# First raw-Bass version of layer norm, cross-attention and top-k routed FFN, software-pipelined over 128 batches on five engines

A Trainium2 kernel in raw Bass, reviewed for correctness before it was run.

## The reference

~~~python
import numpy as np
import jax
import jax.numpy as jnp
def _softmax(x, axis=-1):
    return jax.nn.softmax(x, axis=axis)
def _gelu(x):
    return jax.nn.gelu(x, approximate=True)
def _silu(x):
    return jax.nn.silu(x)
def _sigmoid(x):
    return jax.nn.sigmoid(x)
def _layernorm(x, axis=-1, eps=1e-05):
    m = jnp.mean(x, axis=axis, keepdims=True)
    v = jnp.var(x, axis=axis, keepdims=True)
    return (x - m) / jnp.sqrt(v + eps)
def _scatter_add(tgt, idx, src, axis=0):
    return tgt.at[idx].add(src)
def _segment_sum(src, seg, n):
    return jax.ops.segment_sum(src, seg, n)
kernel_name = 'mk_xattn_ffn_d1_seqx_r4_ac5f2b'
def setup_inputs(seed: int=0):
    np.random.seed(seed)
    _w = jnp.asarray
    def _rec_inputs():
        import jax
        import jax.numpy as jnp
        _rk = jax.random.key(seed)
        x = -0.0002928 + 1 * jax.random.normal(jax.random.fold_in(_rk, 1), (128, 128, 256), jnp.float32)
        _lenS = 128 - jax.random.randint(jax.random.fold_in(_rk, 7), (128,), 0, max(1, 128 // 4) + 1, jnp.int32)
        _lenS2 = 128 - jax.random.randint(jax.random.fold_in(_rk, 8), (128,), 0, max(1, 128 // 4) + 1, jnp.int32)
        _ctx_1024P = jax.random.normal(jax.random.fold_in(_rk, 11), (128, 16, 256), jnp.float32)
        _ctx_1024c = jax.random.dirichlet(jax.random.fold_in(_rk, 511), 0.3 * jnp.ones((16,), jnp.float32), (128, 128))
        _ctx_1024t = jnp.einsum('bsk,bkd->bsd', _ctx_1024c, _ctx_1024P)
        _ctx_1024t = _ctx_1024t * jax.lax.rsqrt(jnp.mean(jnp.square(_ctx_1024t)) + 1e-12) * 0.953939
        ctx_1024 = -1.39393e-06 + 0.999914 * (_ctx_1024t + 0.3 * jax.random.normal(jax.random.fold_in(_rk, 611), (128, 128, 256), jnp.float32))
        return (x, ctx_1024)
    x, ctx_1024 = _rec_inputs()
    def _L0_xattn_setup():
        import jax, jax.numpy as jnp
        import numpy as np
        import math
        B, T, E, H = (2, 512, 256, 16)
        D = E // H
        key = jax.random.key(seed)
        ks = jax.random.split(key, 8)
        s = 1.0 / math.sqrt(E)
        return {'input': jax.random.normal(ks[0], (B, T, E), jnp.float32), 'encoded_features': jax.random.normal(ks[1], (B, T, E), jnp.float32), 'Wq': jax.random.normal(ks[2], (E, E), jnp.float32) * s, 'bq': jnp.zeros((E,), jnp.float32), 'Wkv': jax.random.normal(ks[3], (E, 2 * E), jnp.float32) * s, 'bkv': jnp.zeros((2 * E,), jnp.float32), 'Wo': jax.random.normal(ks[4], (E, E), jnp.float32) * s, 'bo': jnp.zeros((E,), jnp.float32)}
    _L0_xattn_all = _L0_xattn_setup()
    _L0_xattn_in = {k: v for k, v in _L0_xattn_all.items() if k in ('Wq', 'bq', 'Wkv', 'bkv', 'Wo', 'bo')}
    del _L0_xattn_all
    def _L0_ffn_setup():
        import jax, jax.numpy as jnp
        import numpy as np
        CAPACITY_RATIO = 0.75
        key = jax.random.key(seed)
        k1, k2, k3 = jax.random.split(key, 3)
        B, L, D = (4, 2048, 256)
        x = jax.random.normal(k1, (B, L, D), dtype=jnp.float32)
        w_router = jax.random.normal(k2, (D,), dtype=jnp.float32) * 0.02
        w_block = jax.random.normal(k3, (D, D), dtype=jnp.float32) * 0.02
        return {'x': x, 'w_router': w_router, 'w_block': w_block}
    _L0_ffn_all = _L0_ffn_setup()
    _L0_ffn_in = {k: v for k, v in _L0_ffn_all.items() if k in ('w_router', 'w_block')}
    del _L0_ffn_all
    return {'x': x, 'ctx_1024': ctx_1024, 'L0_xattn_Wq': _L0_xattn_in['Wq'], 'L0_xattn_bq': _L0_xattn_in['bq'], 'L0_xattn_Wkv': _L0_xattn_in['Wkv'], 'L0_xattn_bkv': _L0_xattn_in['bkv'], 'L0_xattn_Wo': _L0_xattn_in['Wo'], 'L0_xattn_bo': _L0_xattn_in['bo'], 'L0_ffn_w_router': _L0_ffn_in['w_router'], 'L0_ffn_w_block': _L0_ffn_in['w_block']}
def reference(x, ctx_1024, L0_xattn_Wq, L0_xattn_bq, L0_xattn_Wkv, L0_xattn_bkv, L0_xattn_Wo, L0_xattn_bo, L0_ffn_w_router, L0_ffn_w_block):
    import jax
    import jax.numpy as jnp
    def _L0_xattn_ref(input, encoded_features, Wq, bq, Wkv, bkv, Wo, bo):
        import jax, jax.numpy as jnp
        import numpy as np
        import math
        B, T, E, H = (2, 512, 256, 16)
        D = E // H
        b, tq, _ = input.shape
        tk = encoded_features.shape[1]
        q = (input @ Wq + bq).reshape(b, tq, H, D).transpose(0, 2, 1, 3)
        kv = (encoded_features @ Wkv + bkv).reshape(b, tk, 2, H, D).transpose(2, 0, 3, 1, 4)
        k, v = (kv[0], kv[1])
        scores = jnp.einsum('bhqd,bhkd->bhqk', q, k) / math.sqrt(D)
        attn = jax.nn.softmax(scores, axis=2)
        out = jnp.einsum('bhqk,bhkd->bhqd', attn, v)
        out = out.transpose(0, 2, 1, 3).reshape(b, tq, H * D)
        return out @ Wo + bo
    def _L0_ffn_ref(x, w_router, w_block):
        import jax, jax.numpy as jnp
        import numpy as np
        CAPACITY_RATIO = 0.75
        B, L, D = x.shape
        k = max(1, int(L * CAPACITY_RATIO))
        scores = jnp.einsum('bld,d->bl', x, w_router)
        _, top_idx = jax.lax.top_k(scores, k)
        selected = jnp.take_along_axis(x, top_idx[:, :, None], axis=1)
        processed = jax.nn.gelu(jnp.einsum('bkd,de->bke', selected, w_block))
        batch_idx = jnp.arange(B)[:, None]
        out = x.at[batch_idx, top_idx].set(processed)
        return out
    x = x + _L0_xattn_ref(_layernorm(x, axis=-1), ctx_1024, L0_xattn_Wq, L0_xattn_bq, L0_xattn_Wkv, L0_xattn_bkv, L0_xattn_Wo, L0_xattn_bo)
    x = x + _L0_ffn_ref(_layernorm(x, axis=-1), L0_ffn_w_router, L0_ffn_w_block)
    return x
_drawn_inputs = setup_inputs
def setup_inputs(seed=0):
    import zlib
    import numpy as np
    out = dict(_drawn_inputs(seed))
    spreads = {'L0_xattn_bq': (0.0, 0.1), 'L0_xattn_bkv': (0.0, 0.1), 'L0_xattn_bo': (0.0, 0.1)}
    factors = {}
    for name, (base, spread) in spreads.items():
        noise = np.random.default_rng([zlib.crc32(name.encode()), seed]).standard_normal(out[name].shape)
        drawn = base * np.exp(spread * noise) if base else spread * noise
        out[name] = jnp.asarray(drawn.astype(out[name].dtype))
    for name, factor in factors.items():
        out[name] = (out[name] * factor).astype(out[name].dtype)
    return out
~~~

## The kernel

A first version; none has passed the check yet.

The kernel streams 128 batches through a hand-synchronised pipeline: layer norm, attention with the softmax taken over queries, residual, second layer norm, router scores, and a gated GELU block. Projections run as three float32r products of high and low halves, to get close to fp32 accuracy. Scores are held with keys on partitions, so the softmax is a free-axis reduction and its reciprocal is folded into V. The 32 lowest router scores of each batch are dropped with four rounds of `max` and `match_replace` over groups of eight batches, and the result is x1 + y + keep·(gelu − y).

~~~python
from contextlib import ExitStack
import concourse.bass as bass
from concourse import mybir
def cross_attention_routed_ffn(
    nc: bass.Bass,
    x: bass.AP,
    ctx_in: bass.AP,
    w_q: bass.AP,
    b_q: bass.AP,
    w_kv: bass.AP,
    b_kv: bass.AP,
    w_o: bass.AP,
    b_o: bass.AP,
    w_router: bass.AP,
    w_block: bass.AP,
    out: bass.AP,
):
    f32 = mybir.dt.float32
    f32r = mybir.dt.float32r
    ALU = mybir.AluOpType
    ACT = mybir.ActivationFunctionType
    AX = mybir.AxisListType
    B, T, E = x.shape
    H = 16
    D = E // H
    P = 128
    C = E // P
    J = 4
    KEEP = int(T * 0.75)
    DROP = T - KEEP
    EPS = 1e-5
    LOWEST = -3.4028234663852886e38
    SCALE = 1.0 / D ** 0.5
    assert T == P and E == C * P and B % 16 == 0 and DROP % 8 == 0
    BODY = 16
    GROUP = 8
    ZW = E + 2
    ctx = ExitStack()
    with ctx:
        def sb(name, shape, dt=f32):
            return ctx.enter_context(nc.sbuf_tensor(name, shape, dt))
        def sem(name):
            return ctx.enter_context(nc.semaphore(name))
        x_sb = sb("x_sb", [P, 8, E])
        c_sb = sb("c_sb", [P, 8, E])
        xb_sb = sb("xb_sb", [P, 8, E])
        xhat = sb("xhat", [P, 2, E])
        t_hi = sb("t_hi", [P, 4, 2, C, 2 * T], f32r)
        t_lo = sb("t_lo", [P, 4, 2, C, 2 * T], f32r)
        q_raw = sb("q_raw", [P, C, 2, T])
        q_eo = sb("q_eo", [P, 2, C, 2, 2, T])
        k_sb = sb("k_sb", [P, 2, C, 2 * T])
        v_sb = sb("v_sb", [P, 2, E])
        v_pad = sb("v_pad", [P, 2, H // 2, 2, 2 * D])
        e_sb = sb("e_sb", [P, 2, J, C, 2, T])
        o_hi = sb("o_hi", [P, 2, E], f32r)
        o_lo = sb("o_lo", [P, 2, E], f32r)
        x1_sb = sb("x1_sb", [P, 4, E])
        y_sb = sb("y_sb", [P, 16, E])
        y_hi = sb("y_hi", [P, 2, E], f32r)
        y_lo = sb("y_lo", [P, 2, E], f32r)
        z_sb = sb("z_sb", [P, 16, ZW])
        s_sb = sb("s_sb", [P, 16, E])
        w_hi = {n: sb(f"w_{n}_hi", [P, C, ZW if n == "z" else E], f32r) for n in "qkvoz"}
        w_lo = {n: sb(f"w_{n}_lo", [P, C, ZW if n == "z" else E], f32r) for n in "qkvoz"}
        bq_sb = sb("bq_sb", [P, C])
        bk_sb = sb("bk_sb", [P, C])
        bv_sb = sb("bv_sb", [P, E])
        bo_sb = sb("bo_sb", [P, E])
        ident = sb("ident", [P, P])
        head_mask = sb("head_mask", [P, 2])
        eps_sb = sb("eps_sb", [P, 1])
        minus_half = sb("minus_half", [P, 1])
        st1 = sb("st1", [P, 2, 6])
        mv1 = sb("mv1", [P, 4, 2])
        ve1 = sb("ve1", [P, 4])
        rstd1 = sb("rstd1", [P, 4])
        st2 = sb("st2", [P, 2, 6])
        mv2 = sb("mv2", [P, 4, 2])
        ve2 = sb("ve2", [P, 4])
        rstd2 = sb("rstd2", [P, 4])
        neg_max = sb("neg_max", [P, 2, H])
        sums = sb("sums", [P, 2, H])
        recip = sb("recip", [P, 2, H])
        fence_sb = sb("fence_sb", [1, 1])
        cand = sb("cand", [GROUP, T])
        top8 = sb("top8", [GROUP, 8])
        keep_row = sb("keep_row", [GROUP, T])
        keep_col = sb("keep_col", [P, 2, GROUP])
        raw = e_sb[:, :, :, :, :, :].rearrange("p a b c d e -> p (a b c d e)")
        raw_w, at = {}, 0
        for n in "qkvoz":
            width = ZW if n == "z" else E
            raw_w[n] = raw[:, at:at + C * width].rearrange("p (c e) -> p c e", c=C)
            at += C * width
        ps_s = ctx.enter_context(nc.psum_tensor("ps_s", [P, J, C, 2, T], f32))
        ps_a = ctx.enter_context(nc.psum_tensor("ps_a", [P, 512], f32))
        ps_y = ctx.enter_context(nc.psum_tensor("ps_y", [P, 512], f32))
        ps_t = ctx.enter_context(nc.psum_tensor("ps_t", [P, 512], f32))
        ps_q = ctx.enter_context(nc.psum_tensor("ps_q", [P, 512], f32))
        x_in = [sem(f"x_in{i}") for i in range(8)]
        c_in = [sem(f"c_in{i}") for i in range(8)]
        stored = [sem(f"stored{i}") for i in range(4)]
        w_in = sem("w_in")
        const_ready = sem("const_ready")
        mask_step = sem("mask_step")
        v_pad_zero = sem("v_pad_zero")
        parity_ready = sem("parity_ready")
        head_mask_ready = sem("head_mask_ready")
        w_hi_ready = sem("w_hi_ready")
        w_lo_ready = sem("w_lo_ready")
        st1_ready, mv1_ready, ve1_ready, rstd1_ready = sem("st1_r"), sem("mv1_r"), sem("ve1_r"), sem("rstd1_r")
        st2_ready, mv2_ready, ve2_ready, rstd2_ready = sem("st2_r"), sem("mv2_r"), sem("ve2_r"), sem("rstd2_r")
        xhat_ready = sem("xhat_ready")
        xb_ready = sem("xb_ready")
        t_mm = sem("t_mm")
        t_hi_ready = sem("t_hi_ready")
        t_lo_ready = sem("t_lo_ready")
        q_mm = sem("q_mm")
        q_raw_ready = sem("q_raw_ready")
        q_eo_ready = sem("q_eo_ready")
        k_mm = sem("k_mm")
        k_ready = sem("k_ready")
        s_mm = [sem(f"s_mm{j}") for j in range(J)]
        max_ready = [sem(f"max_ready{j}") for j in range(3)]
        exp_ready = [sem(f"exp_ready{j}") for j in range(J)]
        sum01_ready = sem("sum01_ready")
        recip_ready = sem("recip_ready")
        v_mm = sem("v_mm")
        v_ready = sem("v_ready")
        v_pad_ready = sem("v_pad_ready")
        a_mm = sem("a_mm")
        o_hi_ready = sem("o_hi_ready")
        o_lo_ready = sem("o_lo_ready")
        o_mm = sem("o_mm")
        x1_ready = sem("x1_ready")
        y_ready = sem("y_ready")
        y_mm = sem("y_mm")
        y_hi_ready = sem("y_hi_ready")
        y_lo_ready = sem("y_lo_ready")
        z_mm = sem("z_mm")
        z_ready = sem("z_ready")
        s_ready = sem("s_ready")
        gelu_ready = sem("gelu_ready")
        d_ready = sem("d_ready")
        score_mm = sem("score_mm")
        cand_ready = sem("cand_ready")
        top_found = sem("top_found")
        top_dropped = sem("top_dropped")
        keep_row_ready = sem("keep_row_ready")
        keep_mm = sem("keep_mm")
        keep_col_ready = sem("keep_col_ready")
        final_ready = sem("final_ready")
        block = ctx.enter_context(nc.Block())
        class Slot:
            def __init__(self, eng, i, u, values):
                self.eng, self.i, self.u, self.values = eng, i, u, values
            def has(self, lag, count=1):
                if not isinstance(self.i, int):
                    return True
                b = BODY * self.i + self.u + lag
                return 0 <= b and b + count <= B
            def rows(self, dram, lag, count):
                b = self.u + lag
                view = dram.rearrange("(n b) t e -> n t b e", b=BODY)
                return view[self.i + b // BODY, :, b % BODY:b % BODY + count, :]
            def wait(self, semaphore, lag):
                k = self.u + lag + 1
                self.wait_value(semaphore, k)
            def wait_value(self, semaphore, k):
                if isinstance(self.i, int):
                    if BODY * self.i + k > 0:
                        self.eng.wait_ge(semaphore, min(BODY * self.i + k, B))
                    return
                assert BODY + k > 0
                if k not in self.values:
                    self.values[k] = self.eng.snap(self.i * BODY + k)
                self.eng.wait_ge(semaphore, self.values[k])
            def wait_dma(self, sems, lag, per):
                b = self.u + lag
                semaphore = sems[(b // per) % len(sems)]
                self.wait_value(semaphore, 16 * (b // 16) + 16)
        def run(eng, slot, first, last):
            n = B // BODY
            for u in range(first, BODY):
                slot(Slot(eng, 0, u, {}))
            with eng.Fori(1, n - 1) as i:
                values = {}
                for u in range(BODY):
                    slot(Slot(eng, i, u, values))
            for u in range(last - (n - 1) * BODY):
                slot(Slot(eng, n - 1, u, {}))
        def group_at(s, phase, lag):
            return s.u % GROUP == phase and s.has(-lag, GROUP)
        FIRST, LAST = -6, B + 10
        @block.sync
        def _(sp):
            for n, src in (("q", w_q), ("k", w_kv[:, 0:E]), ("v", w_kv[:, E:2 * E]), ("o", w_o)):
                sp.dma_start(raw_w[n], src.rearrange("(c p) e -> p c e", p=P)).then_inc(w_in, 16)
            sp.dma_start(raw_w["z"][:, :, 0:E], w_block.rearrange("(c p) e -> p c e", p=P)).then_inc(w_in, 16)
            with nc.allow_non_contiguous_dma(reason="vectors of 256 elements, once"):
                sp.dma_start(raw_w["z"][:, :, E:E + 1], w_router.rearrange("(c p a) -> p c a", p=P, a=1)).then_inc(w_in, 16)
                sp.dma_start(bq_sb[:, :], b_q.rearrange("(c p) -> p c", p=P)).then_inc(w_in, 16)
                sp.dma_start(bk_sb[:, :], b_kv[0:E].rearrange("(c p) -> p c", p=P)).then_inc(w_in, 16)
            sp.dma_start(bv_sb[:, :], b_kv[E:2 * E].rearrange("(a e) -> a e", a=1).to_broadcast([P, E])).then_inc(w_in, 16)
            sp.dma_start(bo_sb[:, :], b_o.rearrange("(a e) -> a e", a=1).to_broadcast([P, E])).then_inc(w_in, 16)
            def slot(s):
                if s.u % 2 == 0 and s.has(10):
                    s.wait(xhat_ready, 3)
                    s.wait(xb_ready, 3)
                    s.wait(t_mm, 3)
                    r = (s.u + 10) % 8
                    n = ((s.u + 10) // 2) % 8
                    sp.dma_start(x_sb[:, r:r + 2, :], s.rows(x, 10, 2)).then_inc(x_in[n], 16)
                    sp.dma_start(c_sb[:, r:r + 2, :], s.rows(ctx_in, 10, 2)).then_inc(c_in[n], 16)
                for phase, lag in ((0, 16), (2, 14)):
                    if s.u % GROUP == phase and s.has(-lag, 4):
                        s.wait(final_ready, 3 - lag)
                        r = (s.u - lag) % 16
                        sp.dma_start(s.rows(out, -lag, 4),
                                     s_sb[:, r:r + 4, :]).then_inc(stored[(r // 4) % 4], 16)
            run(sp, slot, -10, LAST + 3)
            for n in range(4):
                sp.wait_ge(stored[n], B)
        @block.tensor
        def _(pe):
            pe.wait_ge(const_ready, 1)
            pe.wait_ge(w_hi_ready, 1)
            pe.wait_ge(w_lo_ready, 1)
            def three_terms(dst, lhs, rhs):
                terms = [(a, b) for a, b in ((0, 0), (1, 0), (0, 1))]
                for c in range(C):
                    for n, (a, b) in enumerate(terms):
                        last = nc.tensor.matmul(dst, lhs(a, c), rhs(b, c), start=(c == 0 and n == 0),
                                                stop=(c == C - 1 and n == len(terms) - 1))
                return last
            def slot(s):
                u = s.u
                if s.has(0):
                    r2, h = (u // 2) % 2, u % 2
                    if u % 2 == 0:
                        s.wait(q_eo_ready, 1)
                        s.wait(k_ready, 1)
                    for c in range(C):
                        for j in range(J):
                            if c == 0:
                                s.wait(exp_ready[j], -1)
                            rows = slice(32 * j, 32 * j + 32)
                            mm = nc.tensor.matmul(ps_s[:, j, c, :, :], k_sb[rows, r2, c, h * T:(h + 1) * T],
                                                  q_eo[rows, r2, c, h, :, :], start=True, stop=True)
                            if c == C - 1:
                                mm.then_inc(s_mm[j], 1)
                if s.has(-1):
                    r = (u - 1) % 2
                    s.wait(v_pad_ready, -1)
                    s.wait(x1_ready, -2)
                    for c in range(C):
                        for par in range(2):
                            for j in range(J):
                                mm = nc.tensor.matmul(ps_a[32 * j:32 * j + 32, c * T:(c + 1) * T],
                                                      v_pad[:, r, c * J + j, par, :], e_sb[:, r, j, c, par, :],
                                                      start=(par == 0), stop=(par == 1))
                    mm.then_inc(a_mm, 1)
                if s.has(-2):
                    s.wait(y_ready, -2)
                    s.wait(v_ready, -1)
                    for c in range(C):
                        mm = nc.tensor.transpose(ps_y[:, c * T:(c + 1) * T], y_sb[:, (u - 2) % 16, c * P:(c + 1) * P], ident[:, :])
                    mm.then_inc(y_mm, 1)
                if s.has(4):
                    s.wait(xhat_ready, 4)
                    if u % 2 == 0:
                        s.wait_dma(c_in, 4, 2)
                    s.wait(z_ready, -3)
                    for kind in range(2):
                        for c in range(C):
                            src = (xhat[:, (u + 4) % 2, c * P:(c + 1) * P] if kind == 0
                                   else c_sb[:, (u + 4) % 8, c * P:(c + 1) * P])
                            n = kind * C + c
                            mm = nc.tensor.transpose(ps_t[:, n * T:(n + 1) * T], src, ident[:, :])
                    mm.then_inc(t_mm, 1)
                kind, lag = (0, 2) if u % 2 == 0 else (1, 1)
                if s.has(lag):
                    pair = ((u + lag) // 2) % 4
                    if kind == 0:
                        s.wait(t_lo_ready, 3)
                        s.wait(k_ready, 1)
                        if group_at(s, 6, 14):
                            s.wait(keep_col_ready, -7)
                    else:
                        s.wait(q_raw_ready, 2)
                        if group_at(s, 3, 11):
                            s.wait(cand_ready, -4)
                    w = "qk"[kind]
                    for m in range(C):
                        mm = three_terms(ps_q[:, m * 2 * T:(m + 1) * 2 * T],
                                         lambda a, c: (w_hi, w_lo)[a][w][:, c, m * P:(m + 1) * P],
                                         lambda a, c: (t_hi, t_lo)[a][:, pair, kind, c, :])
                    mm.then_inc((q_mm, k_mm)[kind], 2)
                if s.has(0):
                    s.wait(y_lo_ready, -2)
                    pair, h = (u // 2) % 4, u % 2
                    three_terms(ps_y[:, 0:E],
                                lambda a, c: (t_hi, t_lo)[a][:, pair, 1, c, h * T:(h + 1) * T],
                                lambda a, c: (w_hi, w_lo)[a]["v"][:, c, :]).then_inc(v_mm, 1)
                if s.has(-1):
                    s.wait(o_lo_ready, -1)
                    three_terms(ps_a[:, 0:E],
                                lambda a, c: (o_hi, o_lo)[a][:, (u - 1) % 2, c * T:(c + 1) * T],
                                lambda a, c: (w_hi, w_lo)[a]["o"][:, c, :]).then_inc(o_mm, 1)
                if s.has(-2):
                    s.wait(y_lo_ready, -2)
                    s.wait(t_lo_ready, 4)
                    three_terms(ps_t[:, 0:ZW],
                                lambda a, c: (y_hi, y_lo)[a][:, (u - 2) % 2, c * T:(c + 1) * T],
                                lambda a, c: (w_hi, w_lo)[a]["z"][:, c, :]).then_inc(z_mm, 1)
                if group_at(s, 2, 10):
                    s.wait(z_ready, -3)
                    s.wait(q_raw_ready, 3)
                    s.wait(keep_col_ready, -11)
                    r = (u - 10) % 16
                    nc.tensor.transpose(ps_q[0:GROUP, 0:T], z_sb[:, r:r + GROUP, E], ident[:, :]).then_inc(score_mm, 8)
                if group_at(s, 5, 13):
                    s.wait(keep_row_ready, -6)
                    s.wait(k_ready, 2)
                    nc.tensor.transpose(ps_q[:, 0:GROUP], keep_row[:, :], ident[0:GROUP, 0:GROUP]).then_inc(keep_mm, 8)
            run(pe, slot, FIRST, LAST)
        @block.scalar
        def _(act):
            act.wait_ge(w_in, 160)
            act.wait_ge(const_ready, 1)
            for n in "qkvoz":
                last = nc.scalar.copy(w_hi[n][:, :, :], raw_w[n])
            last.then_inc(w_hi_ready, 1)
            act.wait_ge(w_lo_ready, 1)
            def exps(s, j):
                r = s.u % 2
                s.wait(max_ready[min(j, 2)], 0)
                if j == 0:
                    s.wait(a_mm, -2)
                for c in range(C):
                    for par in range(2):
                        h = c * 2 * J + 2 * j + par
                        extra = {} if j < 2 else {"accum_out": sums[:, r, h:h + 1]}
                        last = nc.scalar.activation(e_sb[:, r, j, c, par, :], ps_s[:, j, c, par, :], ACT.Exp,
                                                    bias=neg_max[:, r, h:h + 1], **extra)
                last.then_inc(exp_ready[j], 1)
            def slot(s):
                u = s.u
                if s.has(0):
                    exps(s, 0)
                if s.has(-1):
                    s.wait(a_mm, -1)
                    s.wait(o_mm, -3)
                    nc.scalar.copy(o_hi[:, (u - 1) % 2, :], ps_a[:, 0:E]).then_inc(o_hi_ready, 1)
                if s.has(-2):
                    s.wait(y_mm, -2)
                    s.wait(z_mm, -4)
                    nc.scalar.copy(y_hi[:, (u - 2) % 2, :], ps_y[:, 0:E]).then_inc(y_hi_ready, 1)
                if s.has(0):
                    exps(s, 1)
                if s.has(4):
                    s.wait(t_mm, 4)
                    s.wait(v_mm, -4)
                    pair, h = ((u + 4) // 2) % 4, u % 2
                    nc.scalar.copy(t_hi[:, pair, :, :, h * T:(h + 1) * T].rearrange("p k c t -> p (k c) t"),
                                   ps_t[:, :].rearrange("p (n t) -> p n t", t=T)).then_inc(t_hi_ready, 1)
                if s.has(0):
                    exps(s, 2)
                if u % 2 == 1 and s.has(1):
                    s.wait(k_mm, 2)
                    s.wait(s_mm[J - 1], -2)
                    for c in range(C):
                        last = nc.scalar.activation(k_sb[:, ((u + 1) // 2) % 2, c, :], ps_q[:, c * 2 * T:(c + 1) * 2 * T],
                                                    ACT.Identity, bias=bk_sb[:, c:c + 1])
                    last.then_inc(k_ready, 2)
                if s.has(0):
                    exps(s, 3)
                if s.has(-2):
                    s.wait(z_mm, -2)
                    s.wait(final_ready, -16)
                    nc.scalar.copy(z_sb[:, (u - 2) % 16, :], ps_t[:, 0:ZW]).then_inc(z_ready, 1)
                for phase, lag in ((2, 10), (3, 7)):
                    if s.u % GROUP == phase and s.has(-lag, 4):
                        s.wait(z_ready, 3 - lag)
                        r = (u - lag) % 16
                        z = z_sb[:, r:r + 4, 0:E]
                        nc.scalar.activation(z, z, ACT.Gelu_apprx_tanh).then_inc(gelu_ready, 4)
            run(act, slot, FIRST, LAST)
        @block.vector
        def _(dve):
            nc.vector.memset(v_pad[:, :, :, :, :], 0.0).then_inc(v_pad_zero, 1)
            dve.wait_ge(const_ready, 1)
            nc.vector.tensor_reduce(head_mask[:, :], ident[:, :].rearrange("p (g q d) -> p q g d", q=2, d=D), AX.XY,
                                    ALU.add).then_inc(parity_ready, 1)
            dve.wait_ge(parity_ready, 1)
            nc.vector.tensor_scalar(head_mask[:, :], head_mask[:, :], SCALE, None, ALU.mult).then_inc(head_mask_ready, 1)
            dve.wait_ge(w_hi_ready, 1)
            for n in "qkvoz":
                last = nc.vector.tensor_tensor(w_lo[n][:, :, :], raw_w[n], w_hi[n][:, :, :].bitcast(f32), ALU.subtract)
            last.then_inc(w_lo_ready, 1)
            def slot(s):
                u = s.u
                if group_at(s, 3, 11):
                    s.wait(score_mm, -4)
                    nc.vector.tensor_scalar(cand[:, :], ps_q[0:GROUP, 0:T][:, ::-1], -1.0, None, ALU.mult).then_inc(cand_ready, 8)
                if s.has(-1):
                    s.wait(exp_ready[3], -1)
                    s.wait(sum01_ready, -1)
                    nc.vector.reciprocal(recip[:, (u - 1) % 2, :], sums[:, (u - 1) % 2, :]).then_inc(recip_ready, 1)
                if s.has(-2):
                    r = (u - 2) % 4
                    s.wait(rstd2_ready, -2)
                    s.wait(d_ready, -16)
                    nc.vector.tensor_scalar(y_sb[:, (u - 2) % 16, :], x1_sb[:, r, :], mv2[:, r, 0:1], rstd2[:, r:r + 1],
                                            ALU.subtract, ALU.mult).then_inc(y_ready, 1)
                if s.has(6):
                    if u % 2 == 0:
                        s.wait_dma(x_in, 6, 2)
                    nc.vector.bn_stats(st1[:, u % 2, :], x_sb[:, (u + 6) % 8, :]).then_inc(st1_ready, 1)
                if s.has(0):
                    for n, (j0, j1) in enumerate(((0, 1), (1, 2), (2, 4))):
                        s.wait(s_mm[j1 - 1], 0)
                        dst = neg_max[:, u % 2, :].rearrange("p (c j q) -> p j c q", c=C, j=J)[:, j0:j1, :, :]
                        src = ps_s[:, j0:j1, :, :, :]
                        if j1 - j0 == 1:
                            dst, src = dst[:, 0, :, :], src[:, 0, :, :, :]
                        nc.vector.tensor_reduce(dst, src, AX.X, ALU.max, negate=True).then_inc(max_ready[n], 1)
                if s.has(-1):
                    s.wait(o_hi_ready, -1)
                    nc.vector.tensor_tensor(o_lo[:, (u - 1) % 2, :], ps_a[:, 0:E], o_hi[:, (u - 1) % 2, :].bitcast(f32),
                                            ALU.subtract).then_inc(o_lo_ready, 1)
                if s.has(-2):
                    s.wait(y_hi_ready, -2)
                    nc.vector.tensor_tensor(y_lo[:, u % 2, :], ps_y[:, 0:E], y_hi[:, u % 2, :].bitcast(f32),
                                            ALU.subtract).then_inc(y_lo_ready, 1)
                if s.has(4):
                    pair, h = ((u + 4) // 2) % 4, u % 2
                    s.wait(t_hi_ready, 4)
                    part = (slice(None), pair, slice(None), slice(None), slice(h * T, (h + 1) * T))
                    nc.vector.tensor_tensor(t_lo[part].rearrange("p k c t -> p (k c) t"),
                                            ps_t[:, :].rearrange("p (n t) -> p n t", t=T),
                                            t_hi[part].rearrange("p k c t -> p (k c) t").bitcast(f32),
                                            ALU.subtract).then_inc(t_lo_ready, 1)
                if u % 2 == 0 and s.has(2):
                    s.wait(q_mm, 3)
                    s.wait(q_eo_ready, 1)
                    nc.vector.tensor_tensor(q_raw[:, :, :, :].rearrange("p c b t -> p c (b t)"),
                                            ps_q[:, :].rearrange("p (c t) -> p c t", c=C),
                                            bq_sb[:, :].rearrange("p (c a) -> p c a", a=1).to_broadcast([P, C, 2 * T]),
                                            ALU.add).then_inc(q_raw_ready, 2)
                if s.has(0):
                    s.wait(v_mm, 0)
                    s.wait(v_pad_ready, -2)
                    nc.vector.tensor_tensor(v_sb[:, u % 2, :], ps_y[:, 0:E], bv_sb[:, :], ALU.add).then_inc(v_ready, 1)
                    s.wait(exp_ready[1], 0)
                    nc.vector.tensor_reduce(
                        sums[:, u % 2, :].rearrange("p (c j q) -> p j c q", c=C, j=J)[:, 0:2, :, :],
                        e_sb[:, u % 2, 0:2, :, :, :], AX.X, ALU.add).then_inc(sum01_ready, 1)
                if s.has(-1):
                    s.wait(o_mm, -1)
                    s.wait(xb_ready, -1)
                    s.wait(s_ready, -5)
                    r = (u - 1) % 4
                    nc.vector.tensor_tensor(x1_sb[:, r, :], ps_a[:, 0:E], xb_sb[:, (u - 1) % 8, :], ALU.add).then_inc(x1_ready, 1)
                    s.wait(x1_ready, -1)
                    nc.vector.bn_stats(st2[:, (u - 1) % 2, :], x1_sb[:, r, :]).then_inc(st2_ready, 1)
                if s.has(5):
                    r = (u + 5) % 4
                    s.wait(rstd1_ready, 5)
                    s.wait(t_mm, 3)
                    if s.has(6):
                        s.wait(st1_ready, 6)
                    if s.has(-1):
                        s.wait(st2_ready, -1)
                    nc.vector.tensor_scalar(xhat[:, (u + 5) % 2, :], x_sb[:, (u + 5) % 8, :], mv1[:, r, 0:1], rstd1[:, r:r + 1],
                                            ALU.subtract, ALU.mult).then_inc(xhat_ready, 1)
                else:
                    if s.has(6):
                        s.wait(st1_ready, 6)
                    if s.has(-1):
                        s.wait(st2_ready, -1)
                if s.has(6):
                    nc.vector.bn_aggr(mv1[:, (u + 6) % 4, :], st1[:, u % 2, :]).then_inc(mv1_ready, 1)
                if s.has(-1):
                    nc.vector.bn_aggr(mv2[:, (u - 1) % 4, :], st2[:, (u - 1) % 2, :]).then_inc(mv2_ready, 1)
                for phase, lag in ((3, 11), (4, 12)):
                    if group_at(s, phase, lag):
                        for n in range(2):
                            rnd = 2 * (phase - 3) + n
                            if rnd == 0:
                                s.wait(cand_ready, 7 - lag)
                            else:
                                s.wait(top_dropped, 2 * rnd - 1 - lag)
                            fence()
                            nc.vector.max(top8[:, :], cand[:, :]).then_inc(top_found, 2)
                            s.wait(top_found, 2 * rnd + 1 - lag)
                            fence()
                            nc.vector.match_replace(cand[:, :], top8[:, :], cand[:, :], LOWEST).then_inc(top_dropped, 2)
                if group_at(s, 4, 12):
                    s.wait(top_dropped, -5)
                    s.wait(keep_mm, -13)
                    nc.vector.tensor_scalar(keep_row[:, ::-1], cand[:, :], LOWEST, None, ALU.is_gt).then_inc(keep_row_ready, 8)
                if group_at(s, 5, 13):
                    s.wait(keep_mm, -6)
                    nc.vector.tensor_copy(keep_col[:, ((u - 13) // 8) % 2, :], ps_q[:, 0:GROUP]).then_inc(keep_col_ready, 8)
                for phase, lag in ((6, 14), (7, 13), (0, 12), (1, 11)):
                    if u % GROUP == phase and s.has(-lag, 2):
                        s.wait(d_ready, 1 - lag)
                        if phase == 6:
                            s.wait(keep_col_ready, 7 - lag)
                        for b in range(2):
                            k = u - lag + b
                            nc.vector.scalar_tensor_tensor(s_sb[:, k % 16, :], z_sb[:, k % 16, 0:E],
                                                           keep_col[:, (k // 8) % 2, k % 8:k % 8 + 1], s_sb[:, k % 16, :],
                                                           ALU.mult, ALU.add).then_inc(final_ready, 1)
            def fence():
                nc.vector.memset(fence_sb[:, :], 0.0)
            run(dve, slot, FIRST, LAST)
        @block.gpsimd
        def _(pool):
            nc.gpsimd.memset(ident[:, :], 0.0).then_inc(mask_step, 1)
            nc.gpsimd.memset(eps_sb[:, :], EPS).then_inc(mask_step, 1)
            nc.gpsimd.memset(minus_half[:, :], -0.5).then_inc(mask_step, 1)
            nc.gpsimd.memset(raw_w["z"][:, :, E + 1:E + 2], 0.0).then_inc(mask_step, 1)
            pool.wait_ge(mask_step, 4)
            nc.gpsimd.affine_select(out=ident[:, :], in_=ident[:, :], compare_op=ALU.not_equal, fill=1.0, base=0,
                                    pattern=[[-1, P]], channel_multiplier=1).then_inc(const_ready, 1)
            pool.wait_ge(w_in, 160)
            pool.wait_ge(head_mask_ready, 1)
            pool.wait_ge(v_pad_zero, 1)
            def rstd(s, lag, mv, ve, dst, mv_ready, ve_ready, ready):
                r = (s.u + lag) % 4
                s.wait(mv_ready, lag)
                nc.gpsimd.tensor_tensor(ve[:, r:r + 1], mv[:, r, 1:2], eps_sb[:, :], ALU.add).then_inc(ve_ready, 1)
                s.wait(ve_ready, lag)
                nc.gpsimd.tensor_tensor(dst[:, r:r + 1], ve[:, r:r + 1], minus_half[:, :], ALU.pow).then_inc(ready, 1)
            def slot(s):
                u = s.u
                if s.has(-1):
                    r = (u - 1) % 2
                    s.wait(recip_ready, -1)
                    s.wait(v_ready, -1)
                    s.wait(a_mm, -3)
                    for par in range(2):
                        src = v_sb[:, r, :].rearrange("p (g q d) -> p g q d", q=2, d=D)[:, :, par, :]
                        rec = recip[:, r, :].rearrange("p (g q a) -> p g q a", q=2, a=1)[:, :, par, :]
                        last = nc.gpsimd.tensor_tensor(v_pad[:, r, :, par, par * D:(par + 1) * D], src,
                                                       rec.to_broadcast([P, H // 2, D]), ALU.mult)
                    last.then_inc(v_pad_ready, 1)
                if s.has(-2):
                    s.wait(y_ready, -2)
                    if (u - 2) % 4 == 0 and s.has(-18):
                        s.wait_dma(stored, -18, 4)
                    nc.gpsimd.tensor_tensor(s_sb[:, (u - 2) % 16, :], x1_sb[:, (u - 2) % 4, :], y_sb[:, (u - 2) % 16, :],
                                            ALU.add).then_inc(s_ready, 1)
                if s.has(4):
                    if u % 2 == 0:
                        s.wait_dma(x_in, 4, 2)
                    s.wait(x1_ready, -4)
                    nc.gpsimd.tensor_tensor(xb_sb[:, (u + 4) % 8, :], x_sb[:, (u + 4) % 8, :], bo_sb[:, :], ALU.add).then_inc(xb_ready, 1)
                if u % 2 == 0 and s.has(2):
                    s.wait(q_raw_ready, 3)
                    s.wait(s_mm[J - 1], -1)
                    for par in range(2):
                        last = nc.gpsimd.tensor_tensor(q_eo[:, ((u + 2) // 2) % 2, :, :, par, :], q_raw[:, :, :, :],
                                                       head_mask[:, par:par + 1].rearrange("p (a b c) -> p a b c", a=1, b=1).to_broadcast([P, C, 2, T]),
                                                       ALU.mult)
                    last.then_inc(q_eo_ready, 2)
                if s.has(6):
                    rstd(s, 6, mv1, ve1, rstd1, mv1_ready, ve1_ready, rstd1_ready)
                for phase, lag, last_gelu in ((4, 12, 9), (5, 11, 10), (6, 10, 7), (7, 9, 8)):
                    if u % GROUP == phase and s.has(-lag, 2):
                        s.wait(gelu_ready, -last_gelu)
                        for b in range(2):
                            k = (u - lag + b) % 16
                            nc.gpsimd.tensor_tensor(z_sb[:, k, 0:E], z_sb[:, k, 0:E], y_sb[:, k, :], ALU.subtract).then_inc(d_ready, 1)
                if s.has(-1):
                    rstd(s, -1, mv2, ve2, rstd2, mv2_ready, ve2_ready, rstd2_ready)
            run(pool, slot, FIRST, LAST)
_INS = ["x", "ctx_1024", "L0_xattn_Wq", "L0_xattn_bq", "L0_xattn_Wkv", "L0_xattn_bkv", "L0_xattn_Wo", "L0_xattn_bo",
        "L0_ffn_w_router", "L0_ffn_w_block"]
def kernel(**inputs):
    import numpy as _np
    import concourse.bacc as _bacc
    from concourse import mybir as _mybir
    from concourse.bass_utils import run_bass_kernel_spmd as _run
    nc = _bacc.Bacc("TRN2", target_bir_lowering=False, num_devices=1)
    arrays, args = {}, []
    for name in _INS:
        a = _np.ascontiguousarray(inputs[name])
        arrays[f"in_{name}"] = a
        args.append(nc.dram_tensor(f"in_{name}", a.shape, _mybir.dt.from_np(a.dtype), kind="ExternalInput").ap())
    shape = inputs["x"].shape
    args.append(nc.dram_tensor("out", shape, _mybir.dt.float32, kind="ExternalOutput").ap())
    cross_attention_routed_ffn(nc, *args)
    r = _run(nc, [arrays], core_ids=[0])
    return r.results[0]["out"]
~~~

## The check

The check is the build for the chip, then a run in the instruction-level simulator with its race detector on. The run must end, and the outputs must be finite and agree with the reference within bounds. The ways it can end:

A. it passes
B. a data race: two accesses to the same memory (SBUF, PSUM or DRAM) that nothing orders, a PSUM bank conflict among them
C. a semaphore race: a wait that different increments can meet, or an increment or clear that is not ordered with a wait and can change what the wait sees
D. deadlock or hang: instructions wait on each other for ever, whether the build finds the cycle, the simulator stops, or the run times out
E. NaN or inf turns up in an output or on the way
F. wrong values: finite, but they differ from the reference by more than the check allows
G. a read of memory that was never written or still holds another tile's data, or an access out of bounds
H. the build refuses the kernel: no space, an operand or instruction that the hardware rules do not allow, or a check of the builder such as low-precision accumulation
I. the chip stops the program with an error

## The review, before the run

**Space.** SBUF comes to about 183 KB per partition. PSUM is exactly eight banks: `ps_s` has one bank per `j`, and `ps_a`, `ps_y`, `ps_t` and `ps_q` have one each. The weight staging uses 2564 of the 4096 words of `e_sb`. ACT overwrites it only after `act.wait_ge(w_lo_ready, 1)`.

**PSUM reuse, steady state.**
- `ps_a`: A, `o_hi`, `o_lo`, O, `x1`, next A. Each step waits on the one before.
- `ps_y`: transpose, `y_hi`, `y_lo`, V, `v`, next transpose.
- `ps_t`: transpose, `t_hi`, `t_lo`, Z, `z`, next transpose.
- `ps_q`: Q, `q_raw`, optional score transpose and `cand`, K, `k_sb`, optional keep transpose and `keep_col`.
- `ps_s`: bank `j` is rewritten only after `exp_ready[j]`, which itself follows the max.

**PSUM reuse, ends of the pipeline.** Guards drop out here, so each gap was closed separately.
- V(1) overwrites `ps_y` with no `v_ready` wait. The same PE slot has already waited on `v_pad_ready` for batch 0, and Pool waited on `v_ready` before that.
- Early `ps_t` transposes have no Z before them. `xhat(b+4)` follows `t_lo(b+3)` in DVE order, so `s.wait(xhat_ready, 4)` covers it.
- In slots 124 and later, Z(122) no longer has the `z_ready` wait in front. It waits on `y_lo(122)`, which follows `y_hi(122)`, issued on ACT after `z(121)`.
- Y(127) in slot 129 follows Z(126), which waited on `y_lo(126)`.

**Accumulation bits.** Two groups are open at once only in `ps_a`, in different 32-partition quadrants. The Trainium skill's PSUM page makes those independent. The second column chunk starts after the first has finished.

**SBUF rings.**
- `x_sb`/`c_sb`: loading b+10 replaces b+2 and b+3, after `xhat_ready`, `xb_ready` and `t_mm` at lag 3.
- `t_hi`/`t_lo`: four pairs, released by V(b−4).
- `z_sb`, `y_sb`, `s_sb`: sixteen deep, released by `final_ready`, `d_ready` and `stored`.
- `x1_sb`: four deep, released by `s_ready` at −5.
- `recip`, `sums`, `neg_max`, `e_sb`: covered through the chain a_mm, v_pad, recip.

Same-engine reads after writes carry waits (`x1_ready`, `st1_ready`, `ve_ready`, `top_found`).

**Counts.** `w_in` is 10 × 16 = 160. Each `x_in` and `stored` semaphore ends at 8 × 16 = 128, with one transfer in flight on each. Steps of 2, 4 and 8 are met by waits of the same granularity: K waits for b+3 at odd b, and round `rnd` waits for 8g + 2·rnd + 2. In the `Fori` the smallest wait is 16 − 15 = 1. The last finals are in slot 137, and the last store is in SP slot 138.

**Deadlock.** Following one slot, DVE needs S(b), then `o_hi`, `y_hi`, `t_hi`, V and O. Each depends only on earlier DVE work in that slot or on earlier slots. Pool's `stored` wait in slot 8g+18 needs finals from DVE slot 8g+15. No cycle was found.

**Layout and values.**
- Head h = 8c + 2j + par agrees in `head_mask`, `sums`, `v_pad` and the output rows.
- Softmax over axis 2 is over queries, which are on the free axis here.
- Negating and reversing `cand` drops the highest index on ties, as `top_k` does.
- The `LOWEST` test is exact, and the 0.25 scale is applied once.
- The dropped low·low term is near 2^-24. Typical score spacing at the cut is about 0.008, so a flipped token is unlikely.

**Least trust.** The doubt lies in builder rules, not ordering. The code uses operands based at partition 96, `[:, ::-1]` views, compute increments above 1, and dozens of snapped registers in one loop body. The TensorE page of the Trainium skill does list 96 as a tile position. Second is a detector coarser than bytes: the score transpose reads column `E` of `z_sb` while GELU writes columns `0:E` of the same rows.

A 0.56, B 0.12, C 0.03, D 0.05, E 0.02, F 0.07, G 0.02, H 0.12, I 0.01

Forecast: A

## The result

The version passed the check.

## Why

The version passed on its first run, and no earlier try or ablation is shown. The pass shows that the whole holds. Which line carries each part is read from the code, and every "slip" below was not run.

**Score banks.** `ps_s` gives each `j` one bank. PE rewrites bank `j` only after `s.wait(exp_ready[j], -1)`, and each exp waits on its max. For bank 3 nothing earlier in the PE slot covers the last exps of the previous batch. Dropping that wait would let S(b) overwrite scores still being read.

**Transposes against Z in `ps_t`.** Z(u−2) follows `s.wait(t_lo_ready, 4)`, so both readers of the transposes have finished. The other waits ahead of Z, on `o_lo` and `y_lo`, come before `t_lo` in DVE order. Without this line Z could overwrite the bank under `t_hi` or `t_lo`.

**Ends of the pipeline.** A guard that turns false removes its wait, so another line must hold.
- From slot 124 the transposes and their `z_ready` wait stop. Z(122) waits on `y_lo(122)`, which needs `y_hi(122)`, which ACT issues after `z(121)`.
- V(1) has no Y transpose and no `v_ready` wait ahead of it. The A step for batch 0 has already waited on `v_pad_ready`, which Pool raises after waiting on `v_ready`.

**Context loads.** Loading batches u+10 and u+11 replaces u+2 and u+3. `s.wait(t_mm, 3)` demands u+4 transposed batches. `xhat_ready` at u+4 alone guarantees T(u+2) but not T(u+3): xhat(u+3) follows `t_lo(u+2)` in DVE order, and its own `t_mm` wait reaches only T(u+1). Without the `t_mm` wait the DMA could overwrite `c_sb` before its transpose.

**Accumulation.** In A, `for c` encloses `for par`, so column chunk 0 is closed in each quadrant before chunk 1 starts. With `par` outside `c`, the start of chunk 1 would clear chunk 0's written-bits, and chunk 0's second matmul would overwrite its partial sum. On the chip, by the PSUM page, the sums would be wrong with no error raised.

**Counts.** All DMA semaphores for x, c and stores gain 16 per 16 batches, so `16 * (b // 16) + 16` plus `BODY * i` is exact, and 8 × 16 = 128 matches the cap `B`. For d at phase 4, `gelu_ready` must reach 4−9+1 = −4 relative to the first slot of the current eight, just what the first GELU of four batches gives. A lag one group older would let Pool subtract before GELU in the last group. Earlier groups are also covered by Pool's `recip_ready` wait in the same slot, which follows `exp_ready[3]` of a slot after the GELU in ACT order.

**Column sharing in `z_sb`.** The score transpose reads column `E`, and GELU writes `0:E` of the same rows. The first GELU of each group waits on `z_ready` and on nothing that follows the transpose, so these two are not ordered. The second GELU comes after a `z` copy that waits on a Z issued after the transpose, except in the last group. The bytes are disjoint, and the detector did not object.

**Values.** `cand` is negated and reversed, four rounds of eight mark 32 = `DROP` entries with `LOWEST`, and `keep_row[:, ::-1]` restores the order. The softmax sum runs over queries, which lie on the free axis. The 1/4 scale enters once, through `head_mask`.

**Not settled.** The pass gives no error margin, so the size of the dropped low·low term and the distance to a flipped token are unknown. Many waits are also implied by others. For example, `cand_ready` before K is already covered by the A step's `v_pad_ready`. The run does not show which are needed. No chip run is shown.

## On a chip

The Trainium skill's ScalarE page (Activation LUTs) measures `exp` up to 165 ULP off, and a router score near the cut could flip a token. Nothing shown tests the back-to-back `max` and `match_replace` instructions with their `fence()` memsets on a chip, nor the speed of alternating Exp and GELU.

## The review in hindsight

The forecast was right. The deciding step was "Guards drop out here, so each gap was closed separately": it did not stop at the steady state, and for Z(122), V(1) and Y(127) it named the wait that takes over when a guard goes false. The numeric checks of `w_in`, the DMA semaphores and the rounds of `top_found` also stand when recounted.

Its doubt about "builder rules, not ordering" was fair but open: operands at partition 96, reversed views, increments above 1 and many snapped registers could not be settled from the code, and the build accepted them all. The doubt about a detector coarser than bytes was aimed at a pair that really is unordered for the first GELU of each group, and the run closed it.

One weakness is real but harmless. The line for "`recip`, `sums`, `neg_max`, `e_sb`" names a chain without quoting its waits. For `neg_max` one link that holds is `s.wait(exp_ready[3], -1)` ahead of the reciprocal on the same engine, earlier in the slot than the next max; the max's own `s_mm` wait is another, since PE issues S(b) after `exp_ready[j]` of b−1. The figures for low·low size and score spacing were given without working, and the pass does not confirm them.

## What to carry to other kernels

In a hand-synchronised pipeline, list for each PSUM bank the full cycle of writers and readers, then repeat the list for the first and last slots, where a false guard removes its waits. For every ring, turn the lag into a number and compare it with the batch being overwritten, for each reader separately. Where several accumulation groups share a bank and quadrant, check the loop order: a second start clears the first group's bits.
